# A change to a kernel

A Trainium2 kernel in raw Bass. Each change is traced through the code before it is run; then its result is given, and at the end why.

## The inputs

From the reference program:

~~~python
kernel_name = 'mk_lm_tower_d1_tok_ids256_r4_9adb26'
~~~

The reference program's inputs, by name, type and shape:

~~~text
x: int32 [32, 256]
L0_tok_a_n: float32 [50257, 64]
L0_tok_b_n: float32 [50257, 64]
L0_tok_rule_transform: float32 [100, 64, 64]
L0_tok_token_rules: int32 [50257]
L0_tok_proj_w: float32 [64, 64]
L0_tok_proj_b: float32 [64]
L0_attn_w_qkv: float32 [1536, 64]
L0_attn_w_out: float32 [64, 512]
L0_attn_b_out: float32 [64]
L0_ffn_Wg: float32 [64, 8]
L0_ffn_bg: float32 [8]
L0_ffn_W1: float32 [8, 64, 128]
L0_ffn_b1: float32 [8, 128]
L0_ffn_W2: float32 [8, 128, 64]
L0_ffn_b2: float32 [8, 64]
~~~

## The kernel

This version passes the check below. Parts that the changes do not touch are left out, as marked.

~~~python
from contextlib import ExitStack
import concourse.bass as bass
from concourse import mybir
from concourse.alu_op_type import AluOpType as ALU
F32, F16, BF16 = mybir.dt.float32, mybir.dt.float16, mybir.dt.bfloat16
I32, U32 = mybir.dt.int32, mybir.dt.uint32
ACT = mybir.ActivationFunctionType
AX = mybir.AxisListType
P = 128
EPS = 1e-5
PI = 3.141592653589793
ROUND = 12582912.0
RSQRT_SEED = 1597463007.0
NEWTON = 3
SPLIT = 16384.0
FAR, MASKED = -60000.0, 32768.0
class Steps:
    def __init__(self, eng, sem, base=0):
        self.eng, self.sem, self.base, self.n = eng, sem, base, 0
    def go(self, ins):
        ins.then_inc(self.sem, 1)
        self.n += 1
    def sync(self, alone=None):
        self.eng.wait_ge(self.sem, self.base + self.n)
        if alone is not None:
            self.eng.sem_inc(alone, 1)
    def then(self, ins, alone=None):
        self.go(ins)
        self.sync(alone)
def wait_past(eng, sem, value):
    if not isinstance(value, int) or value > 0:
        eng.wait_ge(sem, value)
def program(nc, x, tables, rule_transform, token_rules, proj_w, proj_b, w_qkv, w_out, b_out,
            wg, bg, w1, b1, w2, b2, out):
    B, S = x.shape
    V, NR = token_rules.shape[0], rule_transform.shape[0]
    D = proj_w.shape[0]
    H = w_qkv.shape[0] // (3 * D)
    E, _, HID = w1.shape
    T = B * S
    TPS = S // P
    NC = T // P
    W = 32
    SLOTS = T // W + NR
    SPT = P // W
    NG = SLOTS // SPT
    assert SLOTS % SPT == 0
    NPOS = SLOTS * W
    GB = 8
    NB_FULL, NB_REST = NG // GB, NG % GB
    NBATCH = NB_FULL + (NB_REST > 0)
    QB = GB * SPT
    SPG = 2
    TG = SPG * TPS
    NGRP = B // SPG
    GT = TG * P
    RB = 8
    CPB = 5
    with ExitStack() as ctx:
        def sb(name, shape, dt):
            return ctx.enter_context(nc.sbuf_tensor(name, shape, dt))
        def sem(name):
            return ctx.enter_context(nc.semaphore(name))
        bank = [ctx.enter_context(nc.psum_tensor(f"bank{i}", [P, 512], F32)) for i in range(8)]
        by_position = nc.dram_tensor("by_position", (NPOS, D), F32).ap()
# ... lines 66 to 71 left out
        before = sb("before", [P, P], BF16)
# ... lines 73 to 108 left out
        NH = 8
# ... lines 110 to 123 left out
        h_all = sb("h_all", [P, NC, D], F32)
# ... lines 125 to 172 left out
        NT = TG * (2 * H + 2)
        NT1, NT2 = TG * 2 * H, TG * (2 * H + 1)
        lsq = later("lsq", [P, 2, TG, D], F32)
        lsum = later("lsum", [P, 2, TG], F32)
        lssq = later("lssq", [P, 2, TG], F32)
        nt_u = later("nt_u", [P, NT], F32)
# ... lines 179 to 181 left out
        x1 = [later(f"x1_{p}", [P, TG, D], F32) for p in range(2)]
# ... lines 183 to 186 left out
        ksv = later("ksv", [P, TG, H], F32)
        xs = later("xs", [P, TG, H, D], F32)
# ... lines 189 to 193 left out
        x1_c = later("x1_c", [P, TG, D], F32)
        x2 = later("x2", [P, TG, D], F32)
        x2_16 = later("x2_16", [P, TG, 2, D], F16)
        x2_t = [later(f"x2_t{p}", [P, GT], F16) for p in range(2)]
# ... lines 198 to 204 left out
        x2m_t = [later(f"x2m_t{p}", [D + 2 * E, GT], F16) for p in range(2)]
# ... lines 206 to 239 left out
            sem("slots_mapped"), sem("mapped_ready"), [sem(f"mapped_out{p}") for p in range(2)])
        h_in = [sem(f"h_in{i}") for i in range(NGRP)]
        h_arrived = sem("h_arrived")
        ln1_steps, kvn_steps, ln2_steps, mask_steps, m_steps, h2_ready = (
            sem(n) for n in ("ln1_steps", "kvn_steps", "ln2_steps", "mask_steps", "m_steps", "h2_ready"))
        far_ready = sem("far_ready")
        hb_ready, h2_kept = sem("hb_ready"), sem("h2_kept")
        x1_turned, x1_t_ready, rs_steps = sem("x1_turned"), sem("x1_t_ready"), sem("rs_steps")
        kv_done, sq_ready, sums_ready = sem("kv_done"), sem("sq_ready"), sem("sums_ready")
        xs_ready, g_done, g_ready = sem("xs_ready"), sem("g_done"), sem("g_ready")
        t_done, t_ready, m_done, attn_done = sem("t_done"), sem("t_ready"), sem("m_done"), sem("attn_done")
        x2_turned, x2_t_ready = sem("x2_turned"), sem("x2_t_ready")
        gate_done, mask_turned, mask_t_ready = sem("gate_done"), sem("mask_turned"), sem("mask_t_ready")
        w1_done, gelu_ready, w2_done = sem("w1_done"), sem("gelu_ready"), sem("w2_done")
        y_t_ready, back_done, out_ready, out_sent = (
            sem(n) for n in ("y_t_ready", "back_done", "out_ready", "out_sent"))
        pe_waited, dve_waited, act_waited, pool_waited = (
            sem(n) for n in ("pe_waited", "dve_waited", "act_waited", "pool_waited"))
        LN_STEPS = 5 + 3
        KVN_STEPS = 2 + 1
        ANGLE_STEPS = 3
        RS_STEPS = 2 + 3 * NEWTON
        MASK_STEPS = 3 + 2 * TG + 3
        M_STEPS = 4
        halves = 2 * TG
        def tiles_of(k):
            return GB if k < NB_FULL else NB_REST
        MAPPED = sum(-(-tiles_of(k) * SPT // 8) for k in range(NBATCH))
        FIRST_REST = 2 * (NB_FULL // 2 - 1)
        def cols_by(c):
            return c + 1 + c // 2 + 1
        def at_work(i):
            return tuple(0 <= g < NGRP for g in (i, i - 1, i - 2, i - 3, i + 1, i + 2))
        block = ctx.enter_context(nc.Block())
        @block.sync
        def _(sp):
            sp.dma_start(ids[:, :].rearrange("p (b s) -> p b s", s=TPS),
                         x.rearrange("b (p s) -> p b s", s=TPS)).then_inc(ids_in, 16)
            sp.dma_start(fold[0:D, :].rearrange("d (r e) -> d r e", e=D),
                         rule_transform.rearrange("r d e -> d r e")).then_inc(fold_in, 16)
            sp.dma_start(pwb[:, 0:D], proj_w).then_inc(fold_in, 16)
            sp.dma_start(pwb[:, D:D + 1], proj_b.rearrange("(d o) -> d o", o=1)).then_inc(fold_in, 16)
            sp.dma_start(wn[:, :, :], w_qkv.rearrange("(g e) d -> e g d", e=D)).then_inc(qkv_in, 16)
            sp.dma_start(wo[:, :], w_out).then_inc(wo_in, 16)
            for half in range(2):
                sp.dma_start(w1f[half * D:(half + 1) * D, :, :],
                             w1.rearrange("e d h -> d e h")).then_inc(w1_in, 16)
            sp.dma_start(w2f[:, :, :], w2.rearrange("e h d -> h e d")).then_inc(w2_in, 16)
            for half in range(2):
                sp.dma_start(wgf[half * D:(half + 1) * D, :], wg).then_inc(small_in, 16)
            sp.wait_ge(cleared, 3)
            sp.dma_start(back_w[D + E:D + 2 * E, :], b2).then_inc(small_in, 16)
            sp.dma_start(b1t[:, :], b1).then_inc(small_in, 16)
            sp.dma_start(bg_all[:, :], bg.partition_broadcast(P)).then_inc(small_in, 16)
            sp.dma_start(bo_all[:, :], b_out.partition_broadcast(P)).then_inc(small_in, 16)
            posv = by_position[0:NB_FULL * QB * W, :].rearrange("(k q p) d -> k p q d", p=W, q=QB)
            def store(k, par):
                sp.wait_ge(mapped_ready, 4 * (k + 1))
                sp.dma_start(posv[k], mapped[par].rearrange("p (q d) -> p q d", d=D)
                             ).then_inc(mapped_out[par], 16)
            with sp.Fori(0, NB_FULL // 2) as k:
                store(2 * k, 0)
                store(2 * k + 1, 1)
            if NB_FULL % 2:
                store(NB_FULL - 1, 0)
            if NB_REST:
                sp.wait_ge(mapped_ready, MAPPED)
                sp.dma_start(by_position[NB_FULL * QB * W:NPOS, :].rearrange("(q p) d -> p q d", p=W),
                             mapped[NB_FULL % 2][:, 0:NB_REST * SPT * D].rearrange("p (q d) -> p q d", d=D)
                             ).then_inc(mapped_out[NB_FULL % 2], 16)
            outv = out.rearrange("(g q) (p s) d -> g p q (s d)", q=SPG, s=TPS)
            with sp.Fori(0, NGRP) as g:
                sp.wait_ge(out_ready, g + 1)
                sp.dma_start(outv[g], outb[:, :, :].rearrange("p (q s) d -> p q (s d)", s=TPS)
                             ).then_inc(out_sent, 16)
            sp.wait_ge(out_sent, 16 * NGRP)
        @block.gpsimd
        def _(pool):
            def triangle(c, t, base):
                c.then(pool.memset(t[:, :], 0.0))
                c.then(pool.affine_select(t[:, :], t[:, :], pattern=[[-1, P]], compare_op=ALU.is_ge,
                                          fill=1.0, base=base, channel_multiplier=1))
            def identity(c, t, off, diagonal):
                n = t.shape[1]
                c.then(pool.memset(t[:, :], off))
                c.then(pool.affine_select(t[:, :], t[:, :], pattern=[[-1, n]], compare_op=ALU.not_equal,
                                          fill=diagonal, base=0, channel_multiplier=1))
            def count(c, t, first=0):
                c.then(pool.iota(t[:, :], pattern=[[1, t.shape[1]]], base=first, channel_multiplier=0,
                                 allow_small_or_imprecise_dtypes=True))
# ... lines 330 to 378 left out
            def arrived(g):
                pool.wait_ge(h_in[g], 16 * TG)
                pool.sem_inc(h_arrived, 1)
                pool.tensor_tensor(hb_all[:, g * TG:(g + 1) * TG, :], h_all[:, g * TG:(g + 1) * TG, :],
                                   bo_all[:, :].unsqueeze(1).broadcast_to([P, TG, D]), ALU.add).then_inc(hb_ready, 1)
            for g in range(NGRP):
                for t in range(g * TG, (g + 1) * TG):
# ... lines 386 to 390 left out
            arrived(NGRP - 1)
            def keep_h2(g, par):
                pool.wait_ge(h2_ready, g + 1)
                wait_past(pool, out_sent, 16 * g)
                pool.sem_inc(pool_waited, 1)
                pool.tensor_copy(outb[:, :, :], h2[par]).then_inc(h2_kept, 1)
            keep_h2(0, 0)
            keep_h2(1, 1)
            with pool.Fori(1, NGRP // 2) as k:
                keep_h2(2 * k, 0)
                keep_h2(2 * k + 1, 1)
        @block.scalar
        def _(act):
            act.wait_ge(wc_done, 1)
            act.activation(wc[:, 0:H, :], bank[4][0:D, :].rearrange("p (h d) -> p h d", d=D), ACT.Copy).then_inc(wc_ready, 1)
            act.activation(wc[:, H:2 * H, :], bank[5][0:D, :].rearrange("p (h d) -> p h d", d=D), ACT.Copy).then_inc(wc_ready, 1)
            act.wait_ge(wot_done, 1)
            act.activation(wo_t[:, :, :], bank[7][0:D, :].rearrange("p (h d) -> p h d", d=D), ACT.Copy).then_inc(wot_ready, 1)
            act.wait_ge(fro_copied, 1)
            act.activation(fro_root[:, :], fro_all[:, :], ACT.Sqrt).then_inc(root_ready, 1)
            act.wait_ge(pq_done, 1)
            for i in range(2):
                act.activation(p_t[:, :, i * D:(i + 1) * D],
                               bank[2][:, 0:H // 2 * D].rearrange("p (h d) -> p h d", d=D), ACT.Copy).then_inc(pq_ready, 1)
            act.activation(q_w[:, :, :], bank[3][0:D, :].rearrange("p (h d) -> p h d", d=D), ACT.Copy,
                           scale=1.0 / S).then_inc(pq_ready, 1)
            with act.Fori(0, FOLD_LOOPS) as k:
                for j in range(4):
                    act.wait_ge(folded_done, 4 * k + j + 1)
                    act.activation(fold[0:D + 1, bass.ds(FOLD * (4 * k + j), FOLD)], bank[j][0:D + 1, 0:FOLD],
                                   ACT.Copy).then_inc(folded, 1)
            def trigs(k, tiles):
                lo, hi = trig[:, bass.ds(k * GB, tiles), 0, :], trig[:, bass.ds(k * GB, tiles), 1, :]
                act.wait_ge(angles_ready, k + 1)
                act.sem_inc(act_waited, 1)
                act.activation(lo, hi, ACT.Abs).then_inc(trig_ready, 1)
                act.wait_ge(trig_ready, 3 * k + 1)
                act.sem_inc(act_waited, 1)
                act.activation(hi, hi, ACT.Sin, scale=2 * PI / V).then_inc(trig_ready, 1)
                act.activation(lo, lo, ACT.Sin, scale=-2 * PI / V, bias=half_pi[:, 0:1]).then_inc(trig_ready, 1)
            def turned_evac(k, par, tiles):
                wait_past(act, slots_mapped, 4 * (k - 1))
                for j in range(2):
                    n = min(max(tiles - 4 * j, 0), 4)
                    if n:
                        act.wait_ge(feats_turned, 2 * k + j + 1)
                        act.activation(feats_t[par][0:D + 1, 4 * j * P:(4 * j + n) * P], bank[4 + j][0:D + 1, 0:n * P],
                                       ACT.Copy).then_inc(feats_t_ready, 1)
            def mapped_evac(half, par, tiles, js):
                k = 2 * half + par
                if 0 in js:
                    wait_past(act, mapped_out[par], 16 * half)
                for j in js:
                    n = min(max(tiles * SPT - 8 * j, 0), 8)
                    if n:
                        act.wait_ge(slots_mapped, 4 * k + j + 1)
                        act.activation(mapped[par][:, 8 * j * D:(8 * j + n) * D],
                                       bank[j][0:W, 0:n * D], ACT.Copy).then_inc(mapped_ready, 1)
            def batch(half, par, tiles, tiles1, tiles2):
                k = 2 * half + par
                if tiles2:
                    trigs(k + 2, tiles2)
                mapped_evac(half, par, tiles, (0, 1))
                if tiles1:
                    turned_evac(k + 1, 1 - par, tiles1)
                mapped_evac(half, par, tiles, (2, 3))
# ... lines 457 to 467 left out
            def x1_evac(g, par):
                act.wait_ge(x1_turned, g + 1)
                wait_past(act, attn_done, g - 1)
                act.activation(x1_t[par][:, :], bank[1][:, :].bitcast(F16)[:, 0:GT], ACT.Copy).then_inc(x1_t_ready, 1)
            def square(g, j):
                act.wait_ge(kv_done, halves * g + j + 1)
                wait_past(act, sums_ready, halves * g + j - 3)
                act.activation(sq[:, j % 4, :], bank[j % 2][:, :], ACT.Square).then_inc(sq_ready, 1)
            def g_evac(g):
                for s in range(SPG):
                    act.wait_ge(g_done, SPG * g + s + 1)
                    act.activation(g_sb[:, s, :], bank[2 + s][0:D, :], ACT.Copy).then_inc(g_ready, 1)
            def t_evac(g, s):
                wait_past(act, m_done, g)
                act.wait_ge(t_done, SPG * g + s + 1)
                act.activation(t_sb[:, :, s, :], bank[2 + s][:, 0:H // 2 * D].rearrange("p (h d) -> p h d", d=D),
                               ACT.Copy).then_inc(t_ready, 1)
            act.wait_ge(const_made, CONSTS)
            act.activation(w1_m[D:D + 2 * E, :, :], far[:, :, :], ACT.Copy).then_inc(far_ready, 1)
            def x2_evac(g, par):
                act.wait_ge(x2_turned, g + 1)
                wait_past(act, w1_done, E * (g - 1))
                x2_turned_16 = bank[7][:, :].bitcast(F16)
                act.activation(x2_t[par][:, :], x2_turned_16[:, 0:GT], ACT.Copy).then_inc(x2_t_ready, 1)
                act.activation(x2m_t[par][0:D, :], x2_turned_16[0:D, 0:GT], ACT.Copy).then_inc(x2_t_ready, 1)
            def mask_evac(g, par):
                act.wait_ge(mask_turned, g + 1)
                wait_past(act, back_done, g - 1)
                masks = bank[7][0:2 * E, :].bitcast(BF16)[:, 0:GT]
                act.activation(x2m_t[par][D:D + 2 * E, :], masks, ACT.Copy).then_inc(mask_t_ready, 1)
                act.activation(y_t[par][D:D + 2 * E, :], masks, ACT.Copy).then_inc(mask_t_ready, 1)
            def gelu(g, e):
                act.wait_ge(w1_done, E * g + e + 1)
                wait_past(act, w2_done, E * g + e - 1)
                act.activation(hid[:, e % 2, :], bank[4 + e % 2][:, :], ACT.Gelu, bias=b1t[:, e:e + 1],
                               scale=scale_dn[:, 2 * H + e:2 * H + e + 1]).then_inc(gelu_ready, 1)
            def y_evac(g, par):
                act.wait_ge(w2_done, E * g + E)
                wait_past(act, back_done, g - 1)
                act.activation(y_t[par][0:D, :], bank[6][0:D, :], ACT.Copy).then_inc(y_t_ready, 1)
            def step(i, par, att, mid, ffn, end, more, _):
                def squares(*js):
                    if att:
                        for j in js:
                            square(i, j)
                def gelus(*es):
                    if ffn:
                        for e in es:
                            gelu(i - 2, e)
                squares(0, 1)
                if mid:
                    t_evac(i - 1, 0)
                squares(2, 3)
                if mid:
                    t_evac(i - 1, 1)
                squares(4, 5, 6, 7)
                if ffn:
                    mask_evac(i - 2, par)
                if end:
                    for e in (5, 6, 7):
                        gelu(i - 3, e)
                gelus(0)
                if end:
                    y_evac(i - 3, 1 - par)
                gelus(1)
                if att:
                    g_evac(i)
                gelus(2)
                if mid:
                    x2_evac(i - 1, 1 - par)
                if more:
                    x1_evac(i + 1, 1 - par)
                gelus(3, 4)
            x1_evac(0, 0)
            for i in range(4):
                step(i, i % 2, *at_work(i))
# ... lines 544 to 549 left out
        def _(pe):
# ... lines 551 to 568 left out
            pe.matmul(bank[6][:, 2 * H:2 * H + E], ones_f[0:D, :], fro[:, 2 * H:2 * H + E], start=True, stop=False)
            pe.matmul(bank[6][:, 2 * H:2 * H + E], ones_f[:, :], b1sq[:, :], start=False, stop=True).then_inc(fro_done, 1)
            pe.wait_ge(wc_ready, 2)
            pe.wait_ge(wot_ready, 1)
# ... lines 573 to 616 left out
            def turn(k, tiles):
                pe.wait_ge(feats_ready, k + 1)
                wait_past(pe, feats_t_ready, 2 * k)
                for j in range(2):
                    for t in range(4 * j, min(4 * j + 4, tiles)):
                        ins = pe.transpose(bank[4 + j][0:D + 1, (t - 4 * j) * P:(t - 4 * j + 1) * P], feats[:, t, :],
                                           eye_f[:, :])
                    if 4 * j < tiles:
                        ins.then_inc(feats_turned, 1)
            def map_slots(k, par, tiles, js):
                for j in js:
# ... lines 628 to 642 left out
                    ins.then_inc(slots_mapped, 1)
            def batch(k, par, tiles, tiles1):
                map_slots(k, par, tiles, (0, 1))
                if tiles1:
                    turn(k + 1, tiles1)
                map_slots(k, par, tiles, (2, 3))
# ... lines 649 to 660 left out
            def x1_turn(g):
                pe.wait_ge(ln1_steps, LN_STEPS * (g + 1))
                wait_past(pe, sq_ready, halves * g)
                for t in range(TG):
                    ins = pe.transpose(bank[1][:, :].bitcast(F16)[:, t * P:(t + 1) * P],
                                       x1_16[:, t, :, :].rearrange("p a d -> p (a d)"), eye_16[:, :])
                ins.then_inc(x1_turned, 1)
            def kv(g, par, j):
                if j == 0:
                    pe.wait_ge(x1_t_ready, g + 1)
                wait_past(pe, sq_ready, halves * g + j - 1)
                cols = slice(j % 2 * H * D, (j % 2 + 1) * H * D)
                lhs = x1_t[par][:, j // 2 * P:(j // 2 + 1) * P]
                pe.matmul(bank[j % 2][:, :], lhs, wkv_h[:, cols], start=True, stop=False)
                pe.matmul(bank[j % 2][:, :], lhs, wkv_l[:, cols], start=False, stop=True).then_inc(kv_done, 1)
            def gram(g, par):
                wait_past(pe, m_steps, M_STEPS * g)
                wait_past(pe, h2_ready, g)
                for s in range(SPG):
                    for t in range(TPS):
                        pe.wait_ge(xs_ready, TG * g + s * TPS + t + 1)
                        ins = pe.matmul(bank[2 + s][0:D, :], x1[par][:, s * TPS + t, :],
                                        xs[:, s * TPS + t, :, :].rearrange("p h d -> p (h d)"),
                                        start=(t == 0), stop=(t == TPS - 1))
                    ins.then_inc(g_done, 1)
            def times_q(g, s):
                pe.wait_ge(g_ready, SPG * g + s + 1)
                pe.sem_inc(pe_waited, 1)
                for h in range(H):
                    ins = pe.matmul(bank[2 + s][h % 2 * D:(h % 2 + 1) * D, h // 2 * D:(h // 2 + 1) * D],
                                    g_sb[:, s, h * D:(h + 1) * D], q_w[:, h, :], start=True, stop=True)
                ins.then_inc(t_done, 1)
            def p_times(g):
                pe.wait_ge(t_ready, SPG * (g + 1))
                for h in range(H // 2):
                    ins = pe.matmul(bank[2][:, 0:SPG * D], p_t[:, h, :], t_sb[:, h, :, :].rearrange("p s d -> p (s d)"),
                                    start=(h == 0), stop=(h == H // 2 - 1))
                ins.then_inc(m_done, 1)
            def attend(g, par):
                pe.wait_ge(m_steps, M_STEPS * (g + 1))
                for t in range(TG):
                    for part in range(3):
                        ins = pe.matmul(bank[3][:, t * D:(t + 1) * D], x1_t[par][:, t * P:(t + 1) * P],
                                        m_3[:, part, t // TPS * D:(t // TPS + 1) * D], start=(part == 0), stop=(part == 2))
                ins.then_inc(attn_done, 1)
            def x2_turn(g):
                pe.wait_ge(ln2_steps, LN_STEPS * (g + 1))
                wait_past(pe, out_ready, g - 1)
                for t in range(TG):
                    ins = pe.transpose(bank[7][:, :].bitcast(F16)[:, t * P:(t + 1) * P],
                                       x2_16[:, t, :, :].rearrange("p a d -> p (a d)"), eye_16[:, :])
                ins.then_inc(x2_turned, 1)
            def gate(g, par):
                pe.wait_ge(x2_t_ready, 2 * (g + 1))
                for t in range(TG):
                    for part in range(3):
                        ins = pe.matmul(bank[7][:, t * E:(t + 1) * E], x2_t[par][:, t * P:(t + 1) * P], wg_3[:, part, :],
                                        start=(part == 0), stop=(part == 2))
                ins.then_inc(gate_done, 1)
            def mask_turn(g):
                pe.wait_ge(mask_steps, MASK_STEPS * (g + 1))
                for t in range(TG):
                    ins = pe.transpose(bank[7][0:2 * E, :].bitcast(BF16)[:, t * P:(t + 1) * P],
                                       mask[:, t, :, :].rearrange("p a e -> p (a e)"), eye_bf[:, :])
                ins.then_inc(mask_turned, 1)
            def up(g, par, e):
                if e == 0:
                    pe.wait_ge(mask_t_ready, 2 * (g + 1))
                wait_past(pe, gelu_ready, E * g + e - 1)
                o = bank[4 + e % 2][:, :]
                pe.matmul(o, w1_h[:, e, :], x2_t[par][:, :], start=True, stop=False)
                pe.matmul(o, w1_m[:, e, :], x2m_t[par][:, :], start=False, stop=True).then_inc(w1_done, 1)
            def down(g, e):
                pe.wait_ge(gelu_ready, E * g + e + 1)
                if e == 0:
                    wait_past(pe, y_t_ready, g)
                pe.matmul(bank[6][0:D, :], w2f[:, e, :], hid[:, e % 2, :], start=(e == 0), stop=(e == E - 1)
                          ).then_inc(w2_done, 1)
            def back(g, par, masks):
                pe.wait_ge(y_t_ready, g + 1)
                pe.wait_ge(mask_t_ready, 2 * masks)
                wait_past(pe, out_ready, g)
                for t in range(TG):
                    o = bank[7][:, t * D:(t + 1) * D]
                    ins = pe.matmul(o, y_t[par][:, t * P:(t + 1) * P], back_w[:, :], start=True, stop=True)
                ins.then_inc(back_done, 1)
            def step(i, par, att, mid, ffn, end, more, _):
                def kvs(*js):
                    if att:
                        for j in js:
                            kv(i, par, j)
                def expert(e):
                    if ffn:
                        up(i - 2, par, e)
                        down(i - 2, e - 1)
                kvs(0, 1)
                if mid:
                    times_q(i - 1, 0)
                kvs(2, 3)
                if mid:
                    times_q(i - 1, 1)
                kvs(4, 5, 6)
                if mid:
                    p_times(i - 1)
                kvs(7)
                if ffn:
                    mask_turn(i - 2)
                if end:
                    for e in (5, 6):
                        up(i - 3, 1 - par, e)
                        down(i - 3, e - 1)
                if mid:
                    attend(i - 1, 1 - par)
                if end:
                    up(i - 3, 1 - par, 7)
                    down(i - 3, 6)
                if ffn:
                    up(i - 2, par, 0)
                if end:
                    down(i - 3, 7)
                if ffn:
                    up(i - 2, par, 1)
                    down(i - 2, 0)
                if end:
                    back(i - 3, 1 - par, i - 1 if mid or ffn else NGRP)
                if att:
                    gram(i, par)
                expert(2)
                if mid:
                    x2_turn(i - 1)
                if more:
                    x1_turn(i + 1)
                expert(3)
                if mid:
                    gate(i - 1, 1 - par)
                expert(4)
            pe.wait_ge(const_made, CONSTS)
            pe.wait_ge(far_ready, 1)
            pe.wait_ge(weights_ready, 1)
            pe.wait_ge(mapped_ready, MAPPED)
            x1_turn(0)
            for i in range(4):
                step(i, i % 2, *at_work(i))
            with pe.Fori(2, NGRP // 2 - 1) as k:
                step(2 * k, 0, *at_work(4))
                step(2 * k + 1, 1, *at_work(4))
# ... lines 807 to 809 left out
        def _(dve):
# ... lines 811 to 830 left out
            s.then(dve.tensor_tensor(b1sq[:, :], b1t[:, :], b1t[:, :], ALU.mult))
            dve.tensor_reduce(fro[:, 2 * H:2 * H + E], t3, AX.X, ALU.add).then_inc(fro_ready, 1)
            dve.wait_ge(fro_done, 1)
            s.then(dve.tensor_scalar(fro_all[:, 0:2 * H], bank[6][:, 0:2 * H], 1e-20, None, ALU.add))
# ... lines 835 to 927 left out
            def angles(k, tiles):
                s = Steps(dve, angle_steps, ANGLE_STEPS * k)
                lo, hi = trig[:, bass.ds(k * GB, tiles), 0, :], trig[:, bass.ds(k * GB, tiles), 1, :]
                s.then(dve.tensor_tensor(lo, spos_f[:, bass.ds(k * GB, tiles)].unsqueeze(2).broadcast_to([P, tiles, D]),
                                         freq[:, :].unsqueeze(1).broadcast_to([P, tiles, D]), ALU.mult))
                s.then(dve.tensor_scalar(hi, lo, 1.0 / V, ROUND, ALU.mult, ALU.add))
                s.then(dve.tensor_scalar(hi, hi, ROUND, float(V), ALU.subtract, ALU.mult))
                assert s.n == ANGLE_STEPS
                dve.tensor_tensor(hi, lo, hi, ALU.subtract).then_inc(angles_ready, 1)
            def features(k, tiles):
                dve.wait_ge(rows_arrived, k + 1)
                dve.wait_ge(trig_ready, 3 * (k + 1))
                wait_past(dve, feats_turned, 2 * k)
                r = rows[:, bass.ds(k * GB * 2 * D, tiles * 2 * D)]
                dve.tensor_tensor(r, r, trig[:, bass.ds(k * GB, tiles), :, :].rearrange("p t a d -> p (t a d)"), ALU.mult
                                  ).then_inc(feats_steps, 1)
                dve.wait_ge(feats_steps, k + 1)
                r4 = r.rearrange("p (t a d) -> p t a d", a=2, d=D)
                dve.tensor_tensor(feats[:, 0:tiles, 0:D], r4[:, :, 0, :], r4[:, :, 1, :], ALU.add
                                  ).then_inc(feats_ready, 1)
# ... lines 948 to 959 left out
            def rsqrt(i):
                s = Steps(dve, rs_steps, RS_STEPS * i)
                u, n, y, t = nt_u[:, :], nt_i[:, :], nt_y[:, :], nt_t[:, :]
                s.then(dve.tensor_scalar(n, u.bitcast(I32), 1, None, ALU.logical_shift_right))
                s.then(dve.tensor_scalar(y.bitcast(I32), n, -1.0, RSQRT_SEED, ALU.mult, ALU.add))
                for _ in range(NEWTON):
                    s.then(dve.tensor_tensor(t, y, y, ALU.mult))
                    s.then(dve.scalar_tensor_tensor(t, t, -0.5, u, ALU.mult, ALU.mult))
                    s.then(dve.scalar_tensor_tensor(y, t, 1.5, y, ALU.add, ALU.mult))
                assert s.n == RS_STEPS
            def center_ops(s, h, which, full, col):
                s.then(dve.tensor_reduce(lsum[:, which, :], h, AX.X, ALU.add))
                s.then(dve.scalar_tensor_tensor(full, lsum[:, which, :].unsqueeze(2).broadcast_to([P, TG, D]),
                                                -1.0 / D, h, ALU.mult, ALU.add))
                s.then(dve.tensor_tensor(lsq[:, which, :, :], full, full, ALU.mult))
                s.then(dve.tensor_reduce(lssq[:, which, :], lsq[:, which, :, :], AX.X, ALU.add))
                s.then(dve.tensor_scalar(nt_u[:, col:col + TG], lssq[:, which, :], 1.0 / D, EPS, ALU.mult, ALU.add))
                assert s.n == 5
            def normals(*which):
                for s, centred, full, _, col in which:
                    s.n = 5
                    s.go(dve.tensor_tensor(full, centred, nt_y[:, col:col + TG].unsqueeze(2).broadcast_to([P, TG, D]),
                                           ALU.mult))
                for s, _, full, halves16, _ in which:
                    s.sync()
                    s.go(dve.tensor_copy(halves16[:, :, 0, :], full))
                for s, _, full, halves16, _ in which:
                    s.sync()
                    s.go(dve.tensor_tensor(halves16[:, :, 1, :], full, halves16[:, :, 0, :], ALU.subtract))
                for s, *_ in which:
                    s.sync()
                    assert s.n == LN_STEPS
            def h_of(g):
                return h_all[:, bass.ds(TG * g, TG), :]
            def ln1_center(g):
                dve.wait_ge(h_arrived, g + 1)
                center_ops(Steps(dve, ln1_steps, LN_STEPS * g), h_of(g), 0, x1_c[:, :, :], NT1)
            def ln1_of(g, par):
                wait_past(dve, g_done, SPG * (g - 1))
                wait_past(dve, x1_turned, g)
                return Steps(dve, ln1_steps, LN_STEPS * g), x1_c[:, :, :], x1[par], x1_16, NT1
            def sums(g, j):
                dve.wait_ge(sq_ready, halves * g + j + 1)
                dve.tensor_reduce(ssq[:, j // 2, j % 2 * H:(j % 2 + 1) * H],
                                  sq[:, j % 4, :].rearrange("p (h d) -> p h d", d=D), AX.X, ALU.add
                                  ).then_inc(sums_ready, 1)
            def kv_norms(g):
                s = Steps(dve, kvn_steps, KVN_STEPS * g)
                dve.wait_ge(sums_ready, halves * (g + 1))
                u = nt_u[:, 0:NT1].rearrange("p (t k) -> p t k", k=2 * H)
                s.then(dve.tensor_tensor(u, ssq[:, :, :], inv_c2[:, :].unsqueeze(1).broadcast_to([P, TG, 2 * H]), ALU.mult))
                s.then(dve.tensor_scalar(nt_u[:, 0:NT1], nt_u[:, 0:NT1], EPS, None, ALU.add))
            def scale_x(g, par):
                s = Steps(dve, kvn_steps, KVN_STEPS * g)
                s.n = 2
                y = nt_y[:, 0:NT1].rearrange("p (t a h) -> p t a h", a=2, h=H)
                s.then(dve.tensor_tensor(ksv[:, :, :], y[:, :, 0, :], y[:, :, 1, :], ALU.mult))
                assert s.n == KVN_STEPS
                wait_past(dve, g_done, SPG * g)
                for t in range(TG):
                    dve.tensor_tensor(xs[:, t, :, :], x1[par][:, t, :].unsqueeze(1).broadcast_to([P, H, D]),
                                      ksv[:, t, :].unsqueeze(2).broadcast_to([P, H, D]), ALU.mult).then_inc(xs_ready, 1)
            def split_m(g):
                s = Steps(dve, m_steps, M_STEPS * g)
                dve.wait_ge(m_done, g + 1)
                wait_past(dve, attn_done, g)
                m = bank[2][:, 0:SPG * D]
                s.then(dve.tensor_copy(m_3[:, 0, :], m))
                s.then(dve.tensor_tensor(m_r[:, :], m, m_3[:, 0, :], ALU.subtract))
                s.then(dve.tensor_copy(m_3[:, 1, :], m_r[:, :]))
                s.then(dve.tensor_tensor(m_3[:, 2, :], m_r[:, :], m_3[:, 1, :], ALU.subtract))
                assert s.n == M_STEPS
            def add_attention(g, par):
                dve.wait_ge(hb_ready, g + 1)
                wait_past(dve, h2_kept, g - 1)
                dve.wait_ge(attn_done, g + 1)
                dve.tensor_tensor(h2[par], bank[3][:, 0:TG * D].rearrange("p (t d) -> p t d", d=D),
                                  hb_all[:, bass.ds(TG * g, TG), :], ALU.add).then_inc(h2_ready, 1)
            def ln2_center(g, par):
                dve.wait_ge(h2_ready, g + 1)
                center_ops(Steps(dve, ln2_steps, LN_STEPS * g), h2[par], 1, x2[:, :, :], NT2)
            def ln2_of(g):
                wait_past(dve, x2_turned, g)
                return Steps(dve, ln2_steps, LN_STEPS * g), x2[:, :, :], x2[:, :, :], x2_16, NT2
            def choose(g):
                s = Steps(dve, mask_steps, MASK_STEPS * g)
                dve.wait_ge(gate_done, g + 1)
                wait_past(dve, mask_turned, g)
                s.then(dve.tensor_tensor(score[:, :, :], bank[7][:, 0:TG * E].rearrange("p (t e) -> p t e", e=E),
                                         bg_all[:, :].unsqueeze(1).broadcast_to([P, TG, E]), ALU.add), alone=dve_waited)
                for t in range(TG):
                    s.go(dve.max(top[:, t, :], score[:, t, :]))
                s.sync(alone=dve_waited)
                for t in range(TG):
                    s.go(dve.max_index(top_at[:, t, :], top[:, t, :], score[:, t, :]))
                s.sync()
                s.then(dve.tensor_copy(top_f[:, :, :], top_at[:, :, 0:2]))
                for n, one in enumerate((is0, is1)):
                    s.go(dve.tensor_tensor(one[:, :, :], expert_iota[:, :].unsqueeze(1).broadcast_to([P, TG, E]),
                                             top_f[:, :, n:n + 1].broadcast_to([P, TG, E]), ALU.is_equal))
                s.sync()
                s.then(dve.tensor_tensor(mask[:, :, 1, :], is0[:, :, :], is1[:, :, :], ALU.add))
                s.then(dve.tensor_scalar(mask[:, :, 0, :], mask[:, :, 1, :], -MASKED, MASKED, ALU.mult, ALU.add))
                assert s.n == MASK_STEPS
            def finish(g):
                dve.wait_ge(back_done, g + 1)
                dve.wait_ge(h2_kept, g + 1)
                dve.tensor_tensor(outb[:, :, :], bank[7][:, 0:TG * D].rearrange("p (t d) -> p t d", d=D),
                                  outb[:, :, :], ALU.add).then_inc(out_ready, 1)
            def step(i, par, att, mid, ffn, end, more, more2):
                if att:
                    for j in range(halves):
                        sums(i, j)
                    kv_norms(i)
                if mid:
                    split_m(i - 1)
                    add_attention(i - 1, 1 - par)
                    ln2_center(i - 1, 1 - par)
                if att or mid:
                    rsqrt(i + 1)
                if att:
                    scale_x(i, par)
                if end:
                    finish(i - 3)
                if mid and more:
                    normals(ln2_of(i - 1), ln1_of(i + 1, 1 - par))
                elif mid:
                    normals(ln2_of(i - 1))
                elif more:
                    normals(ln1_of(i + 1, 1 - par))
                if more2:
                    ln1_center(i + 2)
                if mid:
                    choose(i - 1)
            dve.memset(nt_u[:, :], 1.0).then_inc(cleared, 1)
            dve.wait_ge(cleared, 12)
            ln1_center(0)
            rsqrt(0)
            normals(ln1_of(0, 0))
            ln1_center(1)
            for i in range(4):
                step(i, i % 2, *at_work(i))
            with dve.Fori(2, NGRP // 2 - 1) as k:
                step(2 * k, 0, *at_work(4))
                step(2 * k + 1, 1, *at_work(4))
            for i in range(NGRP - 2, NGRP + 3):
                step(i, i % 2, *at_work(i))
CONST_FIRST = 2 + 2 + 1
CONST_SORT = 4 + 4
CONSTS = 2 + 2 + 1 + 2
FOLD = 400
FOLD_LOOPS = 4
RANK_BANKS = 13
def kernel(**inputs):
# ... lines 1114 to 1124 left out
    for name, a in laid.items():
        a = np.ascontiguousarray(a)
        arrays[f"in_{name}"] = a
        args.append(nc.dram_tensor(f"in_{name}", a.shape, mybir.dt.from_np(a.dtype), kind="ExternalInput").ap())
    shape = (*laid["x"].shape, laid["L0_tok_proj_w"].shape[0])
    out = nc.dram_tensor("out_0", shape, F32, kind="ExternalOutput").ap()
# ... lines 1131 to 1134 left out
~~~

## The check

Each version is built for the chip and then run in the instruction-level simulator with its race detector on. The run must end, and the outputs must be finite and agree with the reference within bounds. A version can fail by a data race, a semaphore race, a deadlock, NaN or inf, wrong values, a read of memory that it has not written, or a refusal by the build. The simulator fills memory that was never written with NaN and refuses most reads of bytes that still belong to an earlier tile.

## Change 1, to the kernel above

~~~diff
--- before.py
+++ after.py
@@ -240,9 +240,10 @@
             sem("slots_mapped"), sem("mapped_ready"), [sem(f"mapped_out{p}") for p in range(2)])
         h_in = [sem(f"h_in{i}") for i in range(NGRP)]
         h_arrived = sem("h_arrived")
-        ln1_steps, kvn_steps, ln2_steps, mask_steps, m_steps, h2_ready = (
-            sem(n) for n in ("ln1_steps", "kvn_steps", "ln2_steps", "mask_steps", "m_steps", "h2_ready"))
-        far_ready = sem("far_ready")
+        ln1_steps, kvn_steps, xs_second, ln2_steps, mask_steps, m_steps, h2_ready = (
+            sem(n) for n in ("ln1_steps", "kvn_steps", "xs_second", "ln2_steps", "mask_steps", "m_steps", "h2_ready"))
+        pool_steps = sem("pool_steps")
+        far_ready, x2m_t_ready = sem("far_ready"), sem("x2m_t_ready")
         hb_ready, h2_kept = sem("hb_ready"), sem("h2_kept")
         x1_turned, x1_t_ready, rs_steps = sem("x1_turned"), sem("x1_t_ready"), sem("rs_steps")
         kv_done, sq_ready, sums_ready = sem("kv_done"), sem("sq_ready"), sem("sums_ready")
@@ -255,7 +256,11 @@
             sem(n) for n in ("y_t_ready", "back_done", "out_ready", "out_sent"))
         pe_waited, dve_waited, act_waited, pool_waited = (
             sem(n) for n in ("pe_waited", "dve_waited", "act_waited", "pool_waited"))
-        LN_STEPS = 5 + 3
+        CENTER_STEPS = 6
+        LN_STEPS = CENTER_STEPS + 3
+        HALVES = [D >> k for k in range(1, D.bit_length())]
+        POOL_STEPS = 2 * len(HALVES) + 3
+        POOL_JOINS = 2
         KVN_STEPS = 2 + 1
         ANGLE_STEPS = 3
         RS_STEPS = 2 + 3 * NEWTON
@@ -271,6 +276,21 @@
         def at_work(i):
             return tuple(0 <= g < NGRP for g in (i, i - 1, i - 2, i - 3, i + 1, i + 2))
         block = ctx.enter_context(nc.Block())
+        def h_of(g):
+            return h_all[:, bass.ds(TG * g, TG), :]
+        def center_ops(s, h, which, full, col):
+            e = s.eng
+            s.then(e.tensor_reduce(lsum[:, which, :], h, AX.X, ALU.add))
+            s.then(e.tensor_scalar(lsum[:, which, :], lsum[:, which, :], 1.0 / D, None, ALU.mult))
+            s.then(e.tensor_tensor(full, h, lsum[:, which, :].unsqueeze(2).broadcast_to([P, TG, D]), ALU.subtract))
+            s.then(e.tensor_tensor(lsq[:, which, :, :], full, full, ALU.mult))
+            s.then(e.tensor_reduce(lssq[:, which, :], lsq[:, which, :, :], AX.X, ALU.add))
+            s.then(e.tensor_scalar(nt_u[:, col:col + TG], lssq[:, which, :], 1.0 / D, EPS, ALU.mult, ALU.add))
+            assert s.n == CENTER_STEPS
+        def scale_tiles(e, done, par, tiles):
+            for t in tiles:
+                e.tensor_tensor(xs[:, t, :, :], x1[par][:, t, :].unsqueeze(1).broadcast_to([P, H, D]),
+                                ksv[:, t, :].unsqueeze(2).broadcast_to([P, H, D]), ALU.mult).then_inc(done, 1)
         @block.sync
         def _(sp):
             sp.dma_start(ids[:, :].rearrange("p (b s) -> p b s", s=TPS),
@@ -394,11 +414,45 @@
                 wait_past(pool, out_sent, 16 * g)
                 pool.sem_inc(pool_waited, 1)
                 pool.tensor_copy(outb[:, :, :], h2[par]).then_inc(h2_kept, 1)
-            keep_h2(0, 0)
-            keep_h2(1, 1)
-            with pool.Fori(1, NGRP // 2) as k:
-                keep_h2(2 * k, 0)
-                keep_h2(2 * k + 1, 1)
+            def scale_second(g, par):
+                pool.wait_ge(kvn_steps, KVN_STEPS * (g + 1))
+                wait_past(pool, g_done, SPG * g)
+                scale_tiles(pool, xs_second, par, range(TPS, TG))
+            def ln1_center(g):
+                s = Steps(pool, pool_steps, POOL_STEPS * (g - POOL_JOINS - 2))
+                pool.wait_ge(ln1_steps, LN_STEPS * g)
+                pool.sem_inc(pool_waited, 1)
+                h, part = h_of(g), lsq[:, 0, :, :]
+                def halve(of, n):
+                    s.then(pool.tensor_tensor(part[:, :, 0:n], of[:, :, 0:n], of[:, :, n:2 * n], ALU.add),
+                           alone=pool_waited)
+                halve(h, D // 2)
+                for n in HALVES[1:]:
+                    halve(part, n)
+                s.then(pool.tensor_scalar(lsum[:, 0, :], part[:, :, 0:1].rearrange("p t o -> p (t o)"), 1.0 / D, None,
+                                          ALU.mult), alone=pool_waited)
+                s.then(pool.tensor_tensor(x1_c[:, :, :], h, lsum[:, 0, :].unsqueeze(2).broadcast_to([P, TG, D]),
+                                          ALU.subtract), alone=pool_waited)
+                s.then(pool.tensor_tensor(part, x1_c[:, :, :], x1_c[:, :, :], ALU.mult), alone=pool_waited)
+                for n in HALVES:
+                    halve(part, n)
+                assert s.n == POOL_STEPS
+                pool.tensor_scalar(nt_u[:, NT1:NT1 + TG], part[:, :, 0:1].rearrange("p t o -> p (t o)"), 1.0 / D, EPS,
+                                   ALU.mult, ALU.add).then_inc(ln1_steps, CENTER_STEPS)
+            def step(i, par, att, mid, ffn, end, more, more2):
+                if end:
+                    keep_h2(i - 3, 1 - par)
+                if att:
+                    scale_second(i, par)
+                if more2:
+                    ln1_center(i + 2)
+            for i in range(POOL_JOINS, 4):
+                step(i, i % 2, *at_work(i))
+            with pool.Fori(2, NGRP // 2 - 1) as k:
+                step(2 * k, 0, *at_work(4))
+                step(2 * k + 1, 1, *at_work(4))
+            for i in range(NGRP - 2, NGRP + 3):
+                step(i, i % 2, *at_work(i))
         @block.scalar
         def _(act):
             act.wait_ge(wc_done, 1)
@@ -487,9 +541,10 @@
             def x2_evac(g, par):
                 act.wait_ge(x2_turned, g + 1)
                 wait_past(act, w1_done, E * (g - 1))
-                x2_turned_16 = bank[7][:, :].bitcast(F16)
-                act.activation(x2_t[par][:, :], x2_turned_16[:, 0:GT], ACT.Copy).then_inc(x2_t_ready, 1)
-                act.activation(x2m_t[par][0:D, :], x2_turned_16[0:D, 0:GT], ACT.Copy).then_inc(x2_t_ready, 1)
+                act.activation(x2_t[par][:, :], bank[7][:, :].bitcast(F16)[:, 0:GT], ACT.Copy).then_inc(x2_t_ready, 1)
+            def x2m_copy(g, par):
+                act.wait_ge(x2_t_ready, g + 1)
+                act.activation(x2m_t[par][0:D, :], x2_t[par][0:D, :], ACT.Copy).then_inc(x2m_t_ready, 1)
             def mask_evac(g, par):
                 act.wait_ge(mask_turned, g + 1)
                 wait_past(act, back_done, g - 1)
@@ -537,6 +592,8 @@
                     x2_evac(i - 1, 1 - par)
                 if more:
                     x1_evac(i + 1, 1 - par)
+                if mid:
+                    x2m_copy(i - 1, 1 - par)
                 gelus(3, 4)
             x1_evac(0, 0)
             for i in range(4):
@@ -673,12 +730,17 @@
                 lhs = x1_t[par][:, j // 2 * P:(j // 2 + 1) * P]
                 pe.matmul(bank[j % 2][:, :], lhs, wkv_h[:, cols], start=True, stop=False)
                 pe.matmul(bank[j % 2][:, :], lhs, wkv_l[:, cols], start=False, stop=True).then_inc(kv_done, 1)
-            def gram(g, par):
+            def gram(g, par, in_front):
                 wait_past(pe, m_steps, M_STEPS * g)
                 wait_past(pe, h2_ready, g)
                 for s in range(SPG):
                     for t in range(TPS):
-                        pe.wait_ge(xs_ready, TG * g + s * TPS + t + 1)
+                        if in_front:
+                            pe.wait_ge(xs_ready, TG * g + s * TPS + t + 1)
+                        elif s == 0:
+                            pe.wait_ge(xs_ready, TPS * (g + POOL_JOINS) + t + 1)
+                        else:
+                            pe.wait_ge(xs_second, TPS * (g - POOL_JOINS) + t + 1)
                         ins = pe.matmul(bank[2 + s][0:D, :], x1[par][:, s * TPS + t, :],
                                         xs[:, s * TPS + t, :, :].rearrange("p h d -> p (h d)"),
                                         start=(t == 0), stop=(t == TPS - 1))
@@ -711,7 +773,7 @@
                                        x2_16[:, t, :, :].rearrange("p a d -> p (a d)"), eye_16[:, :])
                 ins.then_inc(x2_turned, 1)
             def gate(g, par):
-                pe.wait_ge(x2_t_ready, 2 * (g + 1))
+                pe.wait_ge(x2_t_ready, g + 1)
                 for t in range(TG):
                     for part in range(3):
                         ins = pe.matmul(bank[7][:, t * E:(t + 1) * E], x2_t[par][:, t * P:(t + 1) * P], wg_3[:, part, :],
@@ -725,6 +787,7 @@
                 ins.then_inc(mask_turned, 1)
             def up(g, par, e):
                 if e == 0:
+                    pe.wait_ge(x2m_t_ready, g + 1)
                     pe.wait_ge(mask_t_ready, 2 * (g + 1))
                 wait_past(pe, gelu_ready, E * g + e - 1)
                 o = bank[4 + e % 2][:, :]
@@ -744,7 +807,7 @@
                     o = bank[7][:, t * D:(t + 1) * D]
                     ins = pe.matmul(o, y_t[par][:, t * P:(t + 1) * P], back_w[:, :], start=True, stop=True)
                 ins.then_inc(back_done, 1)
-            def step(i, par, att, mid, ffn, end, more, _):
+            def step(i, par, att, mid, ffn, end, more, _, in_front=False):
                 def kvs(*js):
                     if att:
                         for j in js:
@@ -784,15 +847,18 @@
                 if end:
                     back(i - 3, 1 - par, i - 1 if mid or ffn else NGRP)
                 if att:
-                    gram(i, par)
+                    gram(i, par, in_front)
                 expert(2)
                 if mid:
                     x2_turn(i - 1)
                 if more:
                     x1_turn(i + 1)
-                expert(3)
+                if ffn:
+                    up(i - 2, par, 3)
                 if mid:
                     gate(i - 1, 1 - par)
+                if ffn:
+                    down(i - 2, 2)
                 expert(4)
             pe.wait_ge(const_made, CONSTS)
             pe.wait_ge(far_ready, 1)
@@ -800,7 +866,7 @@
             pe.wait_ge(mapped_ready, MAPPED)
             x1_turn(0)
             for i in range(4):
-                step(i, i % 2, *at_work(i))
+                step(i, i % 2, *at_work(i), in_front=i < POOL_JOINS)
             with pe.Fori(2, NGRP // 2 - 1) as k:
                 step(2 * k, 0, *at_work(4))
                 step(2 * k + 1, 1, *at_work(4))
@@ -967,17 +1033,9 @@
                     s.then(dve.scalar_tensor_tensor(t, t, -0.5, u, ALU.mult, ALU.mult))
                     s.then(dve.scalar_tensor_tensor(y, t, 1.5, y, ALU.add, ALU.mult))
                 assert s.n == RS_STEPS
-            def center_ops(s, h, which, full, col):
-                s.then(dve.tensor_reduce(lsum[:, which, :], h, AX.X, ALU.add))
-                s.then(dve.scalar_tensor_tensor(full, lsum[:, which, :].unsqueeze(2).broadcast_to([P, TG, D]),
-                                                -1.0 / D, h, ALU.mult, ALU.add))
-                s.then(dve.tensor_tensor(lsq[:, which, :, :], full, full, ALU.mult))
-                s.then(dve.tensor_reduce(lssq[:, which, :], lsq[:, which, :, :], AX.X, ALU.add))
-                s.then(dve.tensor_scalar(nt_u[:, col:col + TG], lssq[:, which, :], 1.0 / D, EPS, ALU.mult, ALU.add))
-                assert s.n == 5
             def normals(*which):
                 for s, centred, full, _, col in which:
-                    s.n = 5
+                    s.n = CENTER_STEPS
                     s.go(dve.tensor_tensor(full, centred, nt_y[:, col:col + TG].unsqueeze(2).broadcast_to([P, TG, D]),
                                            ALU.mult))
                 for s, _, full, halves16, _ in which:
@@ -989,8 +1047,6 @@
                 for s, *_ in which:
                     s.sync()
                     assert s.n == LN_STEPS
-            def h_of(g):
-                return h_all[:, bass.ds(TG * g, TG), :]
             def ln1_center(g):
                 dve.wait_ge(h_arrived, g + 1)
                 center_ops(Steps(dve, ln1_steps, LN_STEPS * g), h_of(g), 0, x1_c[:, :, :], NT1)
@@ -1009,16 +1065,14 @@
                 u = nt_u[:, 0:NT1].rearrange("p (t k) -> p t k", k=2 * H)
                 s.then(dve.tensor_tensor(u, ssq[:, :, :], inv_c2[:, :].unsqueeze(1).broadcast_to([P, TG, 2 * H]), ALU.mult))
                 s.then(dve.tensor_scalar(nt_u[:, 0:NT1], nt_u[:, 0:NT1], EPS, None, ALU.add))
-            def scale_x(g, par):
+            def scale_x(g, par, all_tiles):
                 s = Steps(dve, kvn_steps, KVN_STEPS * g)
                 s.n = 2
                 y = nt_y[:, 0:NT1].rearrange("p (t a h) -> p t a h", a=2, h=H)
+                wait_past(dve, g_done, SPG * g)
                 s.then(dve.tensor_tensor(ksv[:, :, :], y[:, :, 0, :], y[:, :, 1, :], ALU.mult))
                 assert s.n == KVN_STEPS
-                wait_past(dve, g_done, SPG * g)
-                for t in range(TG):
-                    dve.tensor_tensor(xs[:, t, :, :], x1[par][:, t, :].unsqueeze(1).broadcast_to([P, H, D]),
-                                      ksv[:, t, :].unsqueeze(2).broadcast_to([P, H, D]), ALU.mult).then_inc(xs_ready, 1)
+                scale_tiles(dve, xs_ready, par, range(TG) if all_tiles else range(TPS))
             def split_m(g):
                 s = Steps(dve, m_steps, M_STEPS * g)
                 dve.wait_ge(m_done, g + 1)
@@ -1066,7 +1120,7 @@
                 dve.wait_ge(h2_kept, g + 1)
                 dve.tensor_tensor(outb[:, :, :], bank[7][:, 0:TG * D].rearrange("p (t d) -> p t d", d=D),
                                   outb[:, :, :], ALU.add).then_inc(out_ready, 1)
-            def step(i, par, att, mid, ffn, end, more, more2):
+            def step(i, par, att, mid, ffn, end, more, more2, in_front=False):
                 if att:
                     for j in range(halves):
                         sums(i, j)
@@ -1075,10 +1129,12 @@
                     split_m(i - 1)
                     add_attention(i - 1, 1 - par)
                     ln2_center(i - 1, 1 - par)
+                if more:
+                    dve.wait_ge(ln1_steps, LN_STEPS * (i + 1) + CENTER_STEPS)
                 if att or mid:
                     rsqrt(i + 1)
                 if att:
-                    scale_x(i, par)
+                    scale_x(i, par, in_front)
                 if end:
                     finish(i - 3)
                 if mid and more:
@@ -1087,7 +1143,7 @@
                     normals(ln2_of(i - 1))
                 elif more:
                     normals(ln1_of(i + 1, 1 - par))
-                if more2:
+                if more2 and in_front:
                     ln1_center(i + 2)
                 if mid:
                     choose(i - 1)
@@ -1098,7 +1154,7 @@
             normals(ln1_of(0, 0))
             ln1_center(1)
             for i in range(4):
-                step(i, i % 2, *at_work(i))
+                step(i, i % 2, *at_work(i), in_front=i < POOL_JOINS)
             with dve.Fori(2, NGRP // 2 - 1) as k:
                 step(2 * k, 0, *at_work(4))
                 step(2 * k + 1, 1, *at_work(4))
~~~

### Trace

**Step 1: the hunks, in order.**
- Semaphores: `xs_second`, `pool_steps` and `x2m_t_ready` are new.
- Constants: `CENTER_STEPS = 6`, `LN_STEPS = 9`, `HALVES`, `POOL_STEPS`, `POOL_JOINS = 2`.
- `h_of`, `center_ops` (now six ops) and `scale_tiles` move to shared scope.
- Pool: the `keep_h2` loop becomes `step`, with `scale_second` (xs, ksv, x1) and `ln1_center` (lsum, lsq, x1_c, nt_u).
- ACT: `x2_evac` keeps one copy. `x2m_copy` makes the other from `x2_t`.
- PE: `gram` waits on two semaphores, `gate` waits for `g + 1`, `up` waits on `x2m_t_ready`, and `gate` goes before `down(2)`.
- DVE: `scale_x` scales half the tiles from group 2 on, its `g_done` wait moves up, a `ln1_steps` wait precedes `rsqrt`, and centering stops after step 1.

**Step 2: sizes and step counts.** `x1_16` holds 2·D values that are transposed into a 128-partition `x1_t`, so D = 64. The bank of H·D = 512 columns gives H = 8. With a kv half per (tile, side) and `squares(0..7)`, halves = 8, so TG = 4 and TPS = 2. `HALVES` = 32, 16, 8, 4, 2, 1. The pool `ln1_center` makes 6 halvings, 3 ops and 6 halvings, which is 15 = `2 * 6 + 3`, so the assert holds. `center_ops` makes six. `normals` starts at 6 and ends at 9, for ln1 and ln2 alike.

**Step 3: `ln1_steps` with two incrementing engines.** Can the increments mix? DVE centers group 0 (to 6), normalises it (9) and centers group 1 (15). Step 0 waits for 9·1+6 = 15, normalises to 18 and centers group 2 (24). Step 1 waits for 24, reaches 27 and centers group 3 (33). Step 2 waits for 33 and reaches 36, with no DVE centering. Pool step 2 has g = 4, waits for 36 and adds 6 on its last instruction, giving 42. DVE step 3 waits for 9·4+6 = 42. Each side's increments follow a wait on the other's last one, so the sequence is total. PE's `x1_turn` waits for 9(g+1), a value only the DVE increment reaches first. At the tail, i = NGRP-3 centers NGRP-1; i = NGRP-2 has `more` and waits for it; i = NGRP-1 has neither. The counts agree.

**Step 4: is an increment of 6 legal on a compute instruction?** The Trainium skill's key constraints say that compute semaphores increment by 1. All unchanged compute increments printed are 1. The builder's handling of a larger amount is not visible, so this stays an open risk, not a shown failure.

**Step 5: buffers written by pool `ln1_center(i+2)`.** `x1_c` is read by DVE `normals(ln1_of(i+1))`, and the wait for 9(i+2) comes after all its syncs. `lsum[:, 0]` and `lsq[:, 0]` had DVE as writer only up to group 3, finished before 36; ln2 uses index 1. `nt_u[:, 64:68]` is read by `rsqrt(i+1)`, synced before those normals. The next DVE writes go to columns 0:64 and 68:72, which are disjoint. The next `rsqrt` stands behind `dve.wait_ge(ln1_steps, ...)`. `h_all` was awaited by the same engine through `h_in[g]` in `arrived`, all of which come first. No conflict is left here.

**Step 6: pool order and operands.** The skill warns that consecutive Pool instructions are no barrier between Q7 cores. Each dependent pair here is separated by `s.then`, which waits on `pool_steps`, and every op stays in its partitions. The base is 15·(g-4): 0 at g = 4, 15 at g = 5, 30 at k = 2, unbroken. The halving writes exactly over its first input and reads n:2n elsewhere. All operands are SBUF. One question is `part[:, :, 0:1].rearrange("p t o -> p (t o)")`: t has stride 64 and o has size 1, so one stride-64 dim describes it. Whether the builder merges a size-1 dim cannot be read here.

**Step 7: split scaling.** DVE gives `xs_ready` 4 for each of groups 0 and 1, then 2 per group. Gram for g = 2 waits for 2·4+1 = 9 and 10; g = 3 for 11 and 12. `xs_second` for g = 2 is 1 and 2, for g = 3 it is 3 and 4. Loop and tail default to `in_front=False` on PE and DVE. The pool starts at i = 2. All agree.

Could DVE overwrite `ksv` while Pool reads it? `wait_past(dve, g_done, SPG * g)` now stands before the ksv write; g_done = 2g means gram g-1 finished, which waited for pool's tiles. `xs` tiles 2 and 3 are guarded by pool's own `g_done` wait. `x1[par]` is rewritten by `ln1_of(g+2)`, which waits for g_done 2(g+1), after gram g. Pool's read of ksv follows `kvn_steps` 3(g+1): two from `kv_norms`, one from ksv. x1 was synced by DVE before that.

**Step 8: `keep_h2` moved into steps; deadlock?** Step 2 DVE `add_attention(1)` needs no h2_kept. Pool step 2 scales group 2, waits for 36, centers group 4. Pool step 3 keeps h2 of group 0 first. DVE step 3 `add_attention(2)` needs h2_kept 1: available. Step 4: `add_attention(3)` needs 2; `keep_h2(1)` waits for out_sent 16, produced after `finish(0)` in DVE step 3. `finish(0)` needs back_done 1, from PE step 3 before its gram. DVE step 3 waits for 42, which comes from pool step 2. Generally, pool step i waits only on earlier DVE steps before `scale_second`, and its last wait is for step i normals, which need gram i-1. At the tail, i = NGRP+2 keeps group NGRP-1. Parity `1 - par` for i-3 is right. No cycle appears.

**Step 9: ACT and PE.** `x2m_copy(g)` reads `x2_t` after x2_t_ready g+1, the full count now. The write to `x2m_t[par]` is protected by x2_evac's earlier wait for w1_done E·(g-1), on the same queue. `up` with e = 0 waits for x2m_t_ready g+1, made one step before. bank[7] has one reader of the transposes, so `gate` at g+1 is enough. Reordering: `gate` needs `x2_evac`, which follows only gelu 2. `up(3)` needs gelu 1, `down(2)` gelu 2, `up(4)` gelu 2. `down(3)` needs gelu 3, queued after `x2m_copy`, whose input is done. `x1_evac` needs `x1_turn`, queued before `up(3)`. gelu 4 needs `down(2)`. All of them advance.

**Step 10: values.** Both centering forms compute h minus mean and the mean square. Changes are rounding only. `x2m_t` gets the same high half. `kernel`, `later` and some pool lines are partly left out; nothing printed depends on them differently.

**Step 11: weighing.** No race, cycle or miscount follows from the lines. The riskiest new access is Pool's read of `ksv` against the next DVE write, closed by the moved `wait_past(dve, g_done, SPG * g)`. The residual risk is a build refusal over the increment of 6 or the size-1 merge. The forecast is a pass.

Verdict before the run: it passes the check (chance of passing: 82 in 100).

### Result

The version passed the check.

## Why change 1 passed

A near version deadlocked:

~~~text
DeadlockException: Deadlock detected!
simulate(): machine quiescent with 30 timeline(s) still parked — deadlock:
  core 0 I-1753: parked on SemWait { wait: SyncWait { sync_type: semaphore, id: 213, ant_name: Some("g_done"), wait_mode: sem_ge_imm, wait_value: Some(6), wait_reg: None }, receive_overhead_ns: 8 }
  core 0 I-4983: parked on SemWait { wait: SyncWait { sync_type: semaphore, id: 196, ant_name: Some("xs_second"), wait_mode: sem_ge_imm, wait_value: Some(1), wait_reg: None }, receive_overhead_ns: 29 }
[cut]
~~~

From that version to this one:

~~~diff
--- before.py
+++ after.py
@@ -441,12 +441,10 @@
                                    ALU.mult, ALU.add).then_inc(ln1_steps, CENTER_STEPS)
             def step(i, par, att, mid, ffn, end, more, more2):
-                if mid:
-                    keep_h2(i - 1, 1 - par)
+                if end:
+                    keep_h2(i - 3, 1 - par)
                 if att:
                     scale_second(i, par)
                 if more2:
                     ln1_center(i + 2)
-            for i in range(1, POOL_JOINS):
-                keep_h2(i - 1, 1 - i % 2)
             for i in range(POOL_JOINS, 4):
                 step(i, i % 2, *at_work(i))
@@ -454,5 +452,5 @@
                 step(2 * k, 0, *at_work(4))
                 step(2 * k + 1, 1, *at_work(4))
-            for i in range(NGRP - 2, NGRP + 1):
+            for i in range(NGRP - 2, NGRP + 3):
                 step(i, i % 2, *at_work(i))
         @block.scalar
~~~

The fragile place is where Pool's `keep_h2` now shares a queue with `scale_second`. Running `keep_h2(g)` requires `out_sent` 16·g, so group g-1 must be stored first.

In the passing version step i calls `keep_h2(i - 3, 1 - par)`. Step 2 calls none, and step 3 takes group 0, which needs no `out_sent`. Step 4 takes group 1, needing `out_sent` 16, which follows `finish(0)` in DVE step 3. PE's gram of group 2 is therefore fed before any such wait.

The near version called `keep_h2(i - 1, 1 - par)` under `if mid:`. At step 2 that is group 1, parked for `out_sent` 16 ahead of `scale_second(2, ...)`. That store needs `finish(0)`, which needs `back(0, ...)` in PE step 3, behind the gram of group 2.

The message fits the cycle. `xs_second` at 1 is the gram's first wait for its second sequence. `g_done` at 6 is likely ACT's `g_evac(2)` for s = 1, since the first sequence brings only 5. The cut text does not show the Pool wait, but the code gives it.

The rule comes from the code: each engine's waits block everything later in its stream. `ksv` reuse is separately guarded by `wait_past(dve, g_done, SPG * g)`.

The trace in hindsight. The forecast was right. Step 8 decided it: it placed `keep_h2(1)` in step 4, after `finish(0)` in DVE step 3.

Step 6 has one false sentence: "The halving writes exactly over its first input". The call `halve(h, D // 2)` reads `h_all` and writes `lsq`; only the later halvings overwrite their first input. The ordering conclusion stands.

The pass settles that this build and simulator accept `then_inc(ln1_steps, CENTER_STEPS)`, an increment of 6, and the size-1 rearrange. The Trainium skill's key constraints name 1 for compute semaphores, so checker and page disagree there; the chip is not run. Step 5's claim that every `arrived` comes first rests partly on left-out loop lines.

To carry over. When work moves onto an engine whose stream already waits for a late pipeline stage, write out which group each wait needs at the first full step, and check that the stage producing it does not itself sit behind the work queued after that wait.
